# A change to a kernel

A Trainium2 kernel in raw Bass. Each change is traced through the code before it is run; then its result is given, and at the end why.

## The inputs

From the reference program:

~~~python
kernel_name = 'mk_gnn_preln_d1_gnn_r8_3109e3'
_drawn_inputs = setup_inputs
def setup_inputs(seed: int=0):
    np.random.seed(seed)
    _w = jnp.asarray
    def _rec_inputs():
        import jax
        import jax.numpy as jnp
        _gk = jax.random.key(seed)
        x = -0.0003713 + 1 * jax.random.normal(jax.random.fold_in(_gk, 1), (6250, 256), jnp.float32)
        _s = jax.random.randint(jax.random.fold_in(_gk, 2), (100000,), 0, 6250, jnp.int32)
        _d = jax.random.randint(jax.random.fold_in(_gk, 3), (100000,), 0, 6250, jnp.int32)
        _loop = jnp.arange(6250, dtype=jnp.int32)
        src = jnp.concatenate([_s, _d, _loop])
        dst = jnp.concatenate([_d, _s, _loop])
        _o = jnp.argsort(dst, stable=True)
        src = src[_o]
        dst = dst[_o]
        edge_attr_65 = 0.000166551 + 1.00014 * jax.random.normal(jax.random.fold_in(_gk, 11), (206250, 65), jnp.float32)
        return (x, src, dst, edge_attr_65)
    x, src, dst, edge_attr_65 = _rec_inputs()
    def _L0_gnn_setup():
        import jax, jax.numpy as jnp
        import numpy as np
        N_NODES = 6250
        N_EDGES = 100000
        D = 256
        F_EDGE = 64
        LN_EPS = 1e-05
        key = jax.random.key(seed)
        ks = jax.random.split(key, 12)
        s = 0.05
        return {'x': jax.random.normal(ks[0], (N_NODES, D), jnp.float32), 'edge_index': jax.random.randint(ks[1], (2, N_EDGES), 0, N_NODES, jnp.int64), 'edge_attr': jax.random.normal(ks[2], (N_EDGES, F_EDGE + 1), jnp.float32), 'W_e1': jax.random.normal(ks[3], (D, F_EDGE), jnp.float32) * s, 'b_e1': jnp.zeros((D,), jnp.float32), 'W_e2': jax.random.normal(ks[4], (D, D), jnp.float32) * s, 'b_e2': jnp.zeros((D,), jnp.float32), 'W_le': jax.random.normal(ks[5], (D, D), jnp.float32) * s, 'b_le': jnp.zeros((D,), jnp.float32), 'W_g1': jax.random.normal(ks[6], (D, D), jnp.float32) * s, 'b_g1': jnp.zeros((D,), jnp.float32), 'ln_g': jnp.ones((D,), jnp.float32), 'ln_b': jnp.zeros((D,), jnp.float32), 'W_g2': jax.random.normal(ks[7], (D, D), jnp.float32) * s, 'b_g2': jnp.zeros((D,), jnp.float32)}
    _L0_gnn_all = _L0_gnn_setup()
    _L0_gnn_in = {k: v for k, v in _L0_gnn_all.items() if k in ('W_e1', 'b_e1', 'W_e2', 'b_e2', 'W_le', 'b_le', 'W_g1', 'b_g1', 'ln_g', 'ln_b', 'W_g2', 'b_g2')}
    del _L0_gnn_all
    return {'x': x, 'src': src, 'dst': dst, 'edge_attr_65': edge_attr_65, 'L0_gnn_W_e1': _L0_gnn_in['W_e1'], 'L0_gnn_b_e1': _L0_gnn_in['b_e1'], 'L0_gnn_W_e2': _L0_gnn_in['W_e2'], 'L0_gnn_b_e2': _L0_gnn_in['b_e2'], 'L0_gnn_W_le': _L0_gnn_in['W_le'], 'L0_gnn_b_le': _L0_gnn_in['b_le'], 'L0_gnn_W_g1': _L0_gnn_in['W_g1'], 'L0_gnn_b_g1': _L0_gnn_in['b_g1'], 'L0_gnn_ln_g': _L0_gnn_in['ln_g'], 'L0_gnn_ln_b': _L0_gnn_in['ln_b'], 'L0_gnn_W_g2': _L0_gnn_in['W_g2'], 'L0_gnn_b_g2': _L0_gnn_in['b_g2']}
def setup_inputs(seed=0):
    import zlib
    import numpy as np
    out = dict(_drawn_inputs(seed))
    spreads = {'L0_gnn_b_e1': (0.0, 2.0),
     'L0_gnn_b_e2': (0.0, 0.445),
     'L0_gnn_b_le': (0.0, 0.1),
     'L0_gnn_b_g1': (0.0, 2.0),
     'L0_gnn_ln_g': (1.0, 0.2),
     'L0_gnn_ln_b': (0.0, 0.1),
     'L0_gnn_b_g2': (0.0, 0.1)}
    factors = {'edge_attr_65': 4.079, 'L0_gnn_W_e1': 4.893}
    for name, (base, spread) in spreads.items():
        noise = np.random.default_rng([zlib.crc32(name.encode()), seed]).standard_normal(out[name].shape)
        drawn = base * np.exp(spread * noise) if base else spread * noise
        out[name] = jnp.asarray(drawn.astype(out[name].dtype))
    for name, factor in factors.items():
        out[name] = (out[name] * factor).astype(out[name].dtype)
    return out
~~~

## The kernel

This version passes the check below. Parts that the changes do not touch are left out, as marked.

~~~python
import concourse.bass as bass
from concourse import mybir
from contextlib import ExitStack
F32 = mybir.dt.float32
F32R = mybir.dt.float32r
I32 = mybir.dt.int32
ALU = mybir.AluOpType
ACT = mybir.ActivationFunctionType
AX = mybir.AxisListType
N = 6250
E = 206250
D = 256
F = 64
EPS = 1e-05
P = 128
NT = 49
NP = NT * P
LAST = N - (NT - 1) * P
ST = 125
NS = E // ST
TILES = (E + P - 1) // P
FULL = E // P
TAIL = E - FULL * P
UNITS = TILES // 4
GU = 7
GROUPS = (UNITS + GU - 1) // GU
GE = GU * 4 * P
TOP = NP - P
NR = 3
NX = 4
NW = 1
NM = 4
FUSE = 7
SPLIT = 9
EDGES = 1
LATE = 8
FIRST = 8
ASIDE = 4
COUNT = 12
OWN = 9
HOLD = 2
NXT = 3
TILE_AFTER = {g: 6 * ((g - 3) // GU) + (g - 3) % GU for g in range(3, GROUPS) if (g - 3) % GU < GU - 1}
NEED = 8
NODE_GROUPS = [(4 * g, min(4, NT - 4 * g)) for g in range((NT + 3) // 4)]
def gnn(nc, x, src, dst, src_m, dst_m, pol_m, pol, first, attrT, W_e1T, b_e1, b_e1r, W_e2, b_e2, W_leT, b_le,
        W_g1T, b_g1, ln_g, ln_b, W_g2T, b_g2, out):
    ctx = ExitStack()
    with ctx:
        tables = nc.dram_tensor("gather_table", [NP, D], F32, kind="Internal").ap()
        aggd = nc.dram_tensor("aggregate_table", [NP + P, D], F32, kind="Internal").ap()
        def sb(name, shape, dt=F32, c=ctx):
            return c.enter_context(nc.sbuf_tensor(name, shape, dt))
        def sem(name, c=ctx):
            return c.enter_context(nc.semaphore(name))
        bank = [ctx.enter_context(nc.psum_tensor(f"bank{i}", [P, 512], F32)) for i in range(8)]
# ... lines 57 to 59 left out
        aggT = sb("aggT", [P, 2, NP])
# ... lines 61 to 64 left out
        g1r = sb("g1r", [P, D], F32R)
        g2r = sb("g2r", [P, D], F32R)
        onr = sb("onr", [P, P], F32R)
# ... lines 68 to 77 left out
        ble = sb("ble", [P, D])
        lng = sb("lng", [P, 2])
        lnb = sb("lnb", [P, 2])
        wg1 = sb("wg1", [P, 2, D])
        wg2 = sb("wg2", [P, 2, D])
# ... lines 83 to 85 left out
        def setup(c):
            we2 = sb("we2", [P, 2, D], F32, c)
            wle = sb("wle", [P, 2, D], F32, c)
            btmp = sb("btmp", [P, D], F32, c)
# ... lines 90 to 100 left out
            s_w = sem("s_w", c)
            s_i = sem("s_i", c)
# ... lines 103 to 127 left out
            def weights(eng):
                for dst_ap, src_ap in loads:
                    eng.dma_start(dst_ap, src_ap).then_inc(s_w, 16)
            def indices(eng):
                eng.wait_ge(s_z, 3)
                for dst_ap, src_ap in edges:
                    eng.dma_start(dst_ap, src_ap).then_inc(s_i, 16)
            def gpsimd(eng):
                eng.memset(dst_i[:, FULL:TILES], 2 * NP).then_inc(s_z, 1)
                eng.memset(sidx[:, FULL:TILES], 0).then_inc(s_z, 1)
                eng.memset(gt[:, FULL:TILES], 0.0).then_inc(s_z, 1)
                eng.memset(ones[:, :], 1.0).then_inc(s_m, 1)
                eng.memset(onr[:, :].bitcast(F32), 1.0).then_inc(s_m, 1)
                eng.memset(c2r[:, :].bitcast(F32), 0.0).then_inc(s_m, 1)
                eng.memset(g1r[:, :].bitcast(F32), 0.0).then_inc(s_m, 1)
                eng.memset(g2r[:, :].bitcast(F32), 0.0).then_inc(s_m, 1)
                eng.memset(w1r[:, 1, :].bitcast(F32), 0.0).then_inc(s_m, 1)
                eng.iota(iota_i[:, :], pattern=[[1, P]], base=0, channel_multiplier=0).then_inc(s_io, 1)
# ... lines 146 to 149 left out
            def fuse(eng):
                eng.wait_ge(s_w, 16 * len(loads))
                for k in range(2):
                    for m in range(2):
                        eng.matmul(bank[0][:, D * k:D * k + D], we2[:, m, P * k:P * k + P], wle[:, m, :],
                                   start=(m == 0), stop=(m == 1))
                for m in range(2):
                    last = eng.matmul(bank[1][:, 0:D], be2[:, m:m + 1].broadcast_to([P, P]), wle[:, m, :],
                                      start=(m == 0), stop=(m == 1))
                last.then_inc(s_c, 1)
            def count_bad(eng):
                eng.wait_ge(s_bad, 1)
                eng.wait_ge(s_m, 6)
                eng.matmul(bank[6][0:1, D:D + 1], bad[:, 0:1], ones[:, 0:1], start=True, stop=True).then_inc(s_f, 1)
            n = [0]
            def link(eng, ins):
                n[0] += 1
                ins.then_inc(s_v, 1)
                eng.wait_ge(s_v, n[0])
            def vector(eng):
                eng.wait_ge(s_io, 2)
                eng.tensor_copy(iota[:, :], iota_i[:, :])
                yield
                eng.wait_ge(s_w, 16 * len(loads))
                eng.wait_ge(s_m, 6)
                eng.tensor_copy(w1r[0:F, 0, :], w1[0:F, :])
# ... lines 176 to 180 left out
                eng.tensor_tensor(w1r[32:33, 1, :], btmp[32:33, :], btmr[32:33, :].bitcast(F32),
                                  ALU.subtract).then_inc(s_wt, 1)
                yield
                eng.wait_ge(s_c, 1)
# ... lines 185 to 190 left out
                eng.tensor_tensor(wcr[:, 1, :, :], wc[:, :, :], wcr[:, 0, :, :].bitcast(F32),
                                  ALU.subtract).then_inc(s_wt, 1)
                yield
            def slots_and_gates(eng):
                w = 4 * GU
                m = FULL // w
                sv = slot[:, 0:m * w].rearrange("p (g k) -> p g k", k=w)
                bv = base[:, 0:m].rearrange("p (g k) -> p g k", k=1).broadcast_to([P, m, w])
                eng.wait_ge(s_i, 16 * len(edges))
                eng.tensor_copy(base[:, :], first_i[:, :])
                link(eng, eng.tensor_copy(slot[:, :], dst_i[:, :]))
# ... lines 202 to 211 left out
                yield
            def aside(eng):
                eng.memset(low2[:, :], 0.0)
                eng.tensor_copy(need[:, 3:GROUPS], need_i[:, :, :].rearrange("p a b -> p (a b)")[:, 0:GROUPS - 3])
                yield
                link(eng, eng.tensor_copy(g1r[0:1, :], bg1[:, :]))
                eng.tensor_tensor(g1r[32:33, :], bg1[:, :], g1r[0:1, :].bitcast(F32), ALU.subtract)
                yield
                link(eng, eng.tensor_copy(g2r[0:1, :], bg2[:, :]))
                eng.tensor_tensor(g2r[32:33, :], bg2[:, :], g2r[0:1, :].bitcast(F32), ALU.subtract).then_inc(s_gb, 1)
                yield
                eng.tensor_reduce(low2[:, 0:1], slot[:, 0:FULL], axis=AX.X, op=ALU.max)
# ... lines 224 to 229 left out
                eng.tensor_copy(low2[0:TAIL, 2:3], slot[0:TAIL, FULL:TILES])
                link(eng, eng.tensor_copy(low2[0:TAIL, 3:4], slot[0:TAIL, FULL:TILES]))
                yield
                link(eng, eng.tensor_scalar(low2[:, 0:4:2], low2[:, 0:4:2], 0.0, None, ALU.is_gt))
                eng.tensor_scalar(low2[:, 4:5], low2[:, 4:5], 0.0, None, ALU.is_lt)
                link(eng, eng.tensor_scalar(low2[:, 1:4:2], low2[:, 1:4:2], float(1 - P), None, ALU.is_lt))
                eng.tensor_reduce(bad[:, 0:1], low2[:, :], axis=AX.X, op=ALU.max).then_inc(s_bad, 1)
                yield
            def flag(eng):
                eng.wait_ge(s_f, 1)
                eng.tensor_copy(flag_i[:, :], bank[6][0:1, D:D + 1]).then_inc(s_fl, 1)
            return {"weights": weights, "indices": indices, "gpsimd": gpsimd, "fuse": fuse, "count_bad": count_bad,
                    "vector": vector, "edges": slots_and_gates, "aside": aside, "flag": flag, "s_i": s_i, "n_i": 16 * len(edges), "s_w": s_w,
                    "n_w": 16 * len(loads)}
        s_x = [sem(f"s_x{i}") for i in range(len(NODE_GROUPS))]
        def nodes(c, tag, s_o1, s_o, again, cx):
            h = sb(f"h{tag}", [P, 2, 4, D], F32, c)
            nb = sb(f"nb{tag}", [P, NT], F32, c)
            x_sb = sb(f"x_sb{tag}", [P, NT, D], F32, cx)
            G = len(NODE_GROUPS)
            s_z = sem(f"s_z{tag}", c)
            s_bl = sem(f"s_bl{tag}", c)
            s_st = sem(f"s_st{tag}", c)
            s_ag = sem(f"s_ag{tag}", c)
            s_sq = sem(f"s_sq{tag}", c)
# ... lines 255 to 261 left out
            def loads(eng):
                for g, (t, n) in enumerate(NODE_GROUPS[:-1]):
                    eng.dma_start(x_sb[:, t:t + n, :],
                                  x[t * P:(t + n) * P, :].rearrange("(t p) d -> p t d", p=P)).then_inc(s_x[g], 16)
                    if g == 0:
                        eng.dma_start(ble[:, :], b_le[None, :].broadcast_to([P, D])).then_inc(s_bl, 16)
                eng.wait_ge(s_z, 1)
                eng.dma_start(x_sb[0:LAST, NT - 1, :], x[(NT - 1) * P:N, :]).then_inc(s_x[-1], 16)
            def stores(eng):
                for g, (t, n) in enumerate(NODE_GROUPS):
                    eng.wait_ge(s_hb, g + 1)
                    eng.dma_start(tables[t * P:(t + n) * P, :].rearrange("(t p) d -> p t d", p=P),
                                  x_sb[:, t:t + n, :]).then_inc(s_o1 if g < FIRST else s_o, 16)
                    yield g
            def vector(eng):
                eng.memset(x_sb[96:P, NT - 1, :], 0.0).then_inc(s_z, 1)
                def finish_group(g):
                    t, n = NODE_GROUPS[g]
                    eng.wait_ge(s_sq, g + 1)
                    eng.reciprocal(rs[:, t:t + n], rs[:, t:t + n]).then_inc(s_rs, 1)
                    eng.wait_ge(s_rs, g + 1)
                    eng.scalar_tensor_tensor(out=nb[:, t:t + n], in0=mv[:, t:t + n, 0], scalar=-1.0,
                                             in1=rs[:, t:t + n], op0=ALU.mult, op1=ALU.mult).then_inc(s_n, 1)
# ... lines 285 to 301 left out
                def evacuate(g):
                    t, n = NODE_GROUPS[g]
                    eng.wait_ge(s_t, g + 1)
                    for k in range(2):
                        last = eng.copy(aggT[:, k, t * P:(t + n) * P], bank[4 + 2 * (g % 2) + k][:, 0:n * P])
                    last.then_inc(s_e, 1)
                eng.wait_ge(s_id, 3)
                def root(g):
                    t, n = NODE_GROUPS[g]
                    eng.wait_ge(s_ag, g + 1)
                    eng.activation(rs[:, t:t + n], mv[:, t:t + n, 1], ACT.Sqrt, bias=eps[:, 0:1]).then_inc(s_sq, 1)
# ... lines 313 to 344 left out
            def tensor(eng):
                eng.wait_ge(s_id, 3)
                for g, (t, n) in enumerate(NODE_GROUPS):
                    eng.wait_ge(s_h, g + 1)
                    if g >= 2:
                        eng.wait_ge(s_e, g - 1)
                    for j in range(n):
                        for k in range(2):
                            last = eng.transpose(bank[4 + 2 * (g % 2) + k][:, j * P:j * P + P],
                                                 h[:, g % 2, j, k * P:k * P + P], ident[:, :])
                    last.then_inc(s_t, 1)
                    yield g
# ... lines 357 to 360 left out
        s_wg = sem("s_wg")
        s_wt = sem("s_wt")
        s_sl = sem("s_sl")
        s_gb = sem("s_gb")
# ... lines 365 to 375 left out
        def part(u):
            return raw[:, (u // 2) % NR, 512 * (u % 2):512 * (u % 2) + 512]
        def loaded(eng, u):
            eng.wait_ge(r_load[(u // 2) % NR], 32 * ((u // 2) // NR + 1))
        def load_raw(eng, n):
            w = min(1024, E - 1024 * n)
            for r in (0, F):
                eng.dma_start(raw[r:r + F, n % NR, 0:w], attrT[1:1 + F, 1024 * n:1024 * n + w]).then_inc(r_load[n % NR], 16)
        def raw_high(eng, u):
            loaded(eng, u)
            if u >= NM:
                eng.wait_ge(r_l1, 2 * (u - NM) + 2)
            eng.copy(rhi[:, u % NM, :], part(u)).then_inc(r_rh, 1)
        def raw_low(eng, u):
            loaded(eng, u)
            eng.wait_ge(r_rh, u + 1)
            eng.tensor_tensor(rlo[F:P, u % NM, :], part(u)[F:P], rhi[F:P, u % NM, :].bitcast(F32),
                              ALU.subtract).then_inc(r_rl, 1)
        def nodes_again():
            with ExitStack() as c:
# ... lines 396 to 399 left out
                def _(eng):
                    eng.wait_ge(n_o, 16 * NT)
                    b["loads"](eng)
                    for _ in b["stores"](eng):
                        pass
                    eng.wait_ge(s_ob, 16 * len(NODE_GROUPS))
                @block.scalar
                def _(eng):
                    for _ in b["scalar"](eng):
                        pass
                @block.gpsimd
                def _(eng):
                    for _ in b["gpsimd"](eng):
                        pass
                @block.tensor
                def _(eng):
                    for _ in b["tensor"](eng):
                        pass
                @block.vector
                def _(eng):
                    eng.wait_ge(n_o, 16 * NT)
                    for _ in b["vector"](eng):
                        pass
        def edge_path():
            with ExitStack() as c:
# ... lines 425 to 436 left out
                hn = sb("hn", [P, 2, D], F32, c)
                rt = sb("rt", [P, 2, 2, P], F32, c)
                hx = sb("hx", [P, NX, 4, D], F32, c)
                away = b["h"][:, 1, :, :].rearrange("p (a b) (c d) -> p a (b c) d", a=2, c=2)
# ... lines 441 to 450 left out
                r_sg = sem("r_sg", c)
                r_ev = sem("r_ev", c)
                n_x = [sem(f"n_x{i}", c) for i in range(NXT)]
                n_up = sem("n_up", c)
                n_st = sem("n_st", c)
                n_ag = sem("n_ag", c)
                n_sq = sem("n_sq", c)
                n_rs = sem("n_rs", c)
                n_hn = sem("n_hn", c)
                n_tu = sem("n_tu", c)
                n_rt = sem("n_rt", c)
                n_dn = sem("n_dn", c)
                n_y = sem("n_y", c)
                r_tr = sem("r_tr", c)
                r_ad = sem("r_ad", c)
                LA = [bank[0], bank[1]]
                LB = [bank[2], bank[3], bank[4], bank[5]]
                SG = [bank[6], bank[7]]
                def after(t):
                    return min(GU * (t // 6) + t % 6 + 3, GROUPS - 1)
                def home(t):
                    return LA[0] if t == NT - 1 else SG[after(t) % 2]
                def rows(t):
                    return LAST if t == NT - 1 else P
                def seeds(u):
                    return u - 1 + u // 2
                block = c.enter_context(nc.Block())
                @block.sync
                def _(eng):
                    def x_load(t):
                        if t >= NXT:
                            eng.wait_ge(n_o, 16 * (t - NXT + 1))
                        eng.dma_start(xt[0:rows(t), t % NXT, :], x[t * P:t * P + rows(t), :]).then_inc(n_x[t % NXT], 16)
                    def store(t):
                        eng.wait_ge(n_y, t + 1)
                        eng.dma_start(out[t * P:t * P + rows(t), :], xt[0:rows(t), t % NXT, :]).then_inc(n_o, 16)
                    b["loads"](eng)
                    a["weights"](eng)
                    load_raw(eng, 0)
                    for g in b["stores"](eng):
                        if g == EDGES:
                            a["indices"](eng)
                        if g == LATE:
                            load_raw(eng, 1)
                    load_raw(eng, 2)
                    eng.dma_start(wg1[:, :, :], W_g1T.rearrange("(k p) n -> p k n", p=P)).then_inc(s_wg, 16)
                    eng.dma_start(wg2[:, :, :], W_g2T.rearrange("(k p) n -> p k n", p=P)).then_inc(s_wg, 16)
                    eng.wait_ge(s_o1, 16 * FIRST)
                    for t in range(NXT):
                        x_load(t)
                    place = {(GU * g + 23) // 2: t for g, t in TILE_AFTER.items()}
                    done = 0
                    for n in range(NR, (UNITS + 1) // 2):
                        eng.wait_ge(r_rl, 2 * (n - NR) + 2)
                        load_raw(eng, n)
                        if n in place:
                            done = place[n] + 1
                            if done >= 2:
                                x_load(done + 1)
                            store(done - 1)
                    for t in range(done, NT):
                        if t >= 1 and t + 2 < NT:
                            x_load(t + 2)
                        store(t)
                @block.gpsimd
                def _(eng):
                    a["gpsimd"](eng)
                    for _ in b["gpsimd"](eng):
                        pass
                    eng.wait_ge(a["s_i"], a["n_i"])
                    eng.wait_ge(s_o1, 16 * FIRST)
                    eng.wait_ge(s_oa, 16 * (len(NODE_GROUPS) - FIRST))
                    for u in range(UNITS):
                        if u >= NX and u % NW == 0:
                            eng.wait_ge(r_t, 2 * (u + NW - 1 - NX) + 2)
                        for j in range(4):
# ... lines 527 to 531 left out
                def _(eng):
                    def hidden_high(u):
                        if u >= 2:
                            eng.wait_ge(r_l2, 2 * (u - 2) + 2)
                        for k in range(2):
                            eng.wait_ge(r_l1, 2 * u + k + 1)
                            eng.activation(hh[:, u % 2, k, :], LA[k][:, :], ACT.Relu).then_inc(r_hh, 1)
                    def seed(u):
                        eng.wait_ge(r_ml, 2 * (u - 2) + 2)
                        for q in range(u % 2, 2):
                            eng.copy(LB[(2 * u + q) % 4][:, :].rearrange("p (j n) -> p j n", j=2),
                                     c2[:, :].rearrange("p (a n) -> p a n", a=1).broadcast_to([P, 2, D])).then_inc(r_sd, 1)
                    def message_high(u, q):
                        if u >= 2:
                            eng.wait_ge(r_sg, u - 1)
                        eng.wait_ge(r_t, 2 * u + q + 1)
                        eng.activation(mh[:, u % 2, 2 * q:2 * q + 2, :],
                                       LB[(2 * u + q) % 4][:, :].rearrange("p (j n) -> p j n", j=2),
                                       ACT.Relu).then_inc(r_mh, 1)
                    def onehot(u):
                        if u >= 2:
                            eng.wait_ge(r_oh, u - 1)
                        for j in range(4):
                            t = 4 * u + j
                            last = eng.activation(away[:, u % 2, j, :], iota[:, :], ACT.Abs, bias=slot[:, t:t + 1])
                        last.then_inc(r_aw, 1)
                    def onehot_end(u):
                        eng.wait_ge(r_aw, u + 1)
                        if u >= 3:
                            eng.wait_ge(r_sg, u - 2)
                        eng.activation(oh[:, u % 3, :, :], away[:, u % 2, :, :], ACT.Relu, bias=1.0,
                                       scale=-1.0).then_inc(r_oh, 1)
                    def window_out(g):
                        eng.wait_ge(r_sg, min(GU * g + GU, UNITS))
                        if g >= 2:
                            eng.wait_ge(r_tr, g - 1)
                        eng.copy(agw[:, g % 2, :], SG[g % 2][:, 0:D]).then_inc(r_ev, 1)
                    def root(t):
                        eng.wait_ge(n_ag, t + 1)
                        eng.activation(rs[:, t:t + 1], mv[:, t:t + 1, 1], ACT.Sqrt, bias=eps[:, 0:1]).then_inc(n_sq, 1)
                    def lift(t):
                        eng.wait_ge(n_tu, t + 1)
                        if t == 0:
                            eng.wait_ge(a["s_w"], a["n_w"])
                        if t >= 2:
                            eng.wait_ge(n_dn, t - 1)
                        for k in range(2):
                            last = eng.activation(rt[:, t % 2, k, :], home(t)[:, D + k * P:D + k * P + P], ACT.Relu,
                                                  bias=lnb[:, k:k + 1], scale=lng[:, k:k + 1])
                        last.then_inc(n_rt, 1)
# ... lines 582 to 589 left out
                    eng.wait_ge(s_sl, 1)
                    eng.wait_ge(b["s_hb"], len(NODE_GROUPS) - 1)
                    onehot(0)
                    onehot_end(0)
                    raw_high(eng, 2)
                    eng.wait_ge(s_wt, 2)
                    for u in range(UNITS):
                        if u + 1 < UNITS:
# ... lines 598 to 623 left out
                def _(eng):
                    def hidden_low(u):
                        if u >= 2:
                            eng.wait_ge(r_l2, 2 * (u - 2) + 2)
                        for k in range(2):
                            eng.wait_ge(r_hh, 2 * u + k + 1)
                            eng.scalar_tensor_tensor(out=hl[:, u % 2, k, :], in0=LA[k][:, :], scalar=0.0,
                                                     in1=hh[:, u % 2, k, :].bitcast(F32),
                                                     op0=ALU.max, op1=ALU.subtract).then_inc(r_hl, 1)
                    def total(u, q):
                        eng.wait_ge(r_l2, 2 * u + q + 1)
                        for j in range(2):
                            t = 4 * u + 2 * q + j
                            eng.wait_ge(r_hx[t % (4 * NX)], 16 * (t // (4 * NX) + 1))
                            b = LB[(2 * u + q) % 4][:, D * j:D * j + D]
                            last = eng.scalar_tensor_tensor(out=b, in0=b, scalar=gt[:, t:t + 1],
                                                            in1=hx[:, u % NX, 2 * q + j, :],
                                                            op0=ALU.mult, op1=ALU.add)
                        last.then_inc(r_t, 1)
                    def message_low(u):
                        if u >= 2:
                            eng.wait_ge(r_sg, u - 1)
                        for q in range(2):
                            eng.wait_ge(r_mh, 2 * u + q + 1)
                            eng.scalar_tensor_tensor(out=ml[:, u % 2, 2 * q:2 * q + 2, :],
                                                     in0=LB[(2 * u + q) % 4][:, :].rearrange("p (j n) -> p j n", j=2),
                                                     scalar=0.0,
                                                     in1=mh[:, u % 2, 2 * q:2 * q + 2, :].bitcast(F32),
                                                     op0=ALU.max, op1=ALU.subtract).then_inc(r_ml, 1)
                    def window_add(g):
                        b0 = eng.value_load(base_i[0:1, g:g + 1], min_val=0, max_val=TOP)
                        eng.wait_ge(r_tr, g + 1)
                        if g == 0:
                            eng.wait_ge(b["s_e"], len(NODE_GROUPS))
                        if g >= 1:
                            eng.wait_ge(r_ad, g)
                        to = aggT[:, :, bass.ds(b0, P)]
                        eng.tensor_tensor(to, to, SG[g % 2][:, D:D + 2 * P].rearrange("p (k n) -> p k n", k=2),
                                          ALU.add).then_inc(r_ad, 1)
                    def stats(t):
                        eng.wait_ge(n_up, t + 1)
                        eng.bn_stats(st[:, t, :], home(t)[:, 0:D]).then_inc(n_st, 1)
                    def moments(t):
                        eng.wait_ge(n_st, t + 1)
                        eng.bn_aggr(mv[:, t, :], st[:, t, :]).then_inc(n_ag, 1)
                    def invert(t):
                        eng.wait_ge(n_sq, t + 1)
                        eng.reciprocal(rs[:, t:t + 1], rs[:, t:t + 1]).then_inc(n_rs, 1)
                    def norm(t):
                        eng.wait_ge(n_rs, t + 1)
                        if t >= 2:
                            eng.wait_ge(n_tu, t - 1)
                        eng.tensor_scalar(hn[:, t % 2, :], home(t)[:, 0:D], mv[:, t, 0:1], rs[:, t:t + 1],
                                          ALU.subtract, ALU.mult).then_inc(n_hn, 1)
                    def finish(t):
                        eng.wait_ge(n_dn, t + 1)
                        eng.wait_ge(n_x[t % NXT], 16 * (t // NXT + 1))
                        r = rows(t)
                        eng.tensor_tensor(xt[0:r, t % NXT, :], home(t)[0:r, 0:D], xt[0:r, t % NXT, :],
                                          ALU.add).then_inc(n_y, 1)
                    eng.memset(rlo[0:F, :, :].bitcast(F32), 1.0).then_inc(r_one, 1)
                    own = a["vector"](eng)
                    for step in b["vector"](eng):
                        if OWN <= step < OWN + 3:
                            next(own)
                    for _ in own:
                        pass
                    raw_low(eng, 0)
                    raw_low(eng, 1)
                    own = a["edges"](eng)
                    next(own)
                    next(own)
                    aside = a["aside"](eng)
                    hidden_low(0)
                    for _ in own:
                        pass
                    raw_low(eng, 2)
                    for u in range(UNITS):
                        t = TILE_AFTER.get(u // GU - 1)
                        if u + 1 < UNITS:
                            hidden_low(u + 1)
                        if u % GU == 4 and t is not None:
                            stats(t)
                        if u % GU == 5 and t is not None:
                            norm(t)
                        total(u, 0)
                        if u % GU == 4 and t is not None:
                            moments(t)
                        total(u, 1)
                        if u % GU == 0 and u // GU - 2 in TILE_AFTER:
                            finish(TILE_AFTER[u // GU - 2])
                        if u + 3 < UNITS:
                            raw_low(eng, u + 3)
                        message_low(u)
                        if u % GU == 4 and t is not None:
                            invert(t)
                        if u % GU == 1 and u >= GU:
                            window_add(u // GU - 1)
                        if u >= ASIDE:
                            next(aside, None)
                        if u == COUNT + 1:
                            a["flag"](eng)
                    stats(NT - 3)
                    moments(NT - 3)
                    window_add(GROUPS - 1)
                    invert(NT - 3)
                    norm(NT - 3)
                    for t in (NT - 2, NT - 1):
                        stats(t)
                        moments(t)
                    for t in (NT - 2, NT - 1):
                        invert(t)
                        norm(t)
                    finish(NT - 3)
                    finish(NT - 2)
                    finish(NT - 1)
                @block.tensor
                def _(eng):
                    c2w = c2r[:, :].rearrange("p (a n) -> p a n", a=1).broadcast_to([P, 2, D])
                    def first_layer(u):
                        eng.wait_ge(r_rl, u + 1)
                        if u == 0:
                            eng.wait_ge(r_one, 1)
                            eng.wait_ge(s_wt, 1)
                        for k in range(2):
                            if u >= 1:
                                eng.wait_ge(r_hl, 2 * (u - 1) + k + 1)
                            eng.matmul(LA[k][:, :], w1r[:, 0, k * P:k * P + P], rhi[:, u % NM, :], start=True, stop=False)
                            eng.matmul(LA[k][:, :], w1r[:, 1, k * P:k * P + P], rlo[:, u % NM, :],
                                       start=False, stop=True).then_inc(r_l1, 1)
                    def second_layer(u):
                        eng.wait_ge(r_hh, 2 * u + 2)
                        eng.wait_ge(r_hl, 2 * u + 2)
                        if u == 0:
                            eng.wait_ge(s_wt, 2)
                        if u == 1:
                            eng.wait_ge(b["s_e"], len(NODE_GROUPS))
                        for q in range(2):
                            seeded = u >= 2 and (q == 1 or u % 2 == 0)
                            if seeded:
                                eng.wait_ge(r_sd, seeds(u) - 1 + q)
# ... lines 765 to 779 left out
                    def segment(u):
                        g = u // GU
                        eng.wait_ge(r_ml, 2 * u + 2)
                        eng.wait_ge(r_oh, u + 1)
                        if u % GU == 0 and g - 2 in TILE_AFTER:
                            eng.wait_ge(n_y, TILE_AFTER[g - 2] + 1)
                        elif u % GU == 0 and g >= 2:
                            eng.wait_ge(r_ad, g - 1)
                        if u == 2 * GU:
                            eng.wait_ge(s_fl, 1)
                        ends = u % GU == GU - 1 or u == UNITS - 1
                        for j in range(4):
                            for i in range(2):
                                last = eng.matmul(SG[g % 2][:, 0:D], oh[:, u % 3, j, :], mhl[:, u % 2, j, i, :],
                                                  start=(u % GU == 0 and j == 0 and i == 0), stop=(ends and j == 3 and i == 1))
                        last.then_inc(r_sg, 1)
                    def window_turn(g):
                        eng.wait_ge(r_ev, g + 1)
                        for k in range(2):
                            last = eng.transpose(SG[g % 2][:, D + k * P:D + k * P + P], agw[:, g % 2, k * P:k * P + P], ident[:, :])
                        last.then_inc(r_tr, 1)
                    def up(t, k):
                        if k == 0:
                            if t == 0:
                                eng.wait_ge(s_wg, 32)
                                eng.wait_ge(s_gb, 1)
                            eng.wait_ge(r_ad, after(t) + 1)
                            eng.matmul(home(t)[:, 0:D], onr[:, :], g1r[:, :], start=True, stop=False)
                        last = eng.matmul(home(t)[:, 0:D], aggT[:, k, t * P:t * P + P], wg1[:, k, :], start=False, stop=(k == 1))
                        if k == 1:
                            last.then_inc(n_up, 1)
                    def turn(t):
                        eng.wait_ge(n_hn, t + 1)
                        for k in range(2):
                            last = eng.transpose(home(t)[:, D + k * P:D + k * P + P], hn[:, t % 2, k * P:k * P + P], ident[:, :])
                        last.then_inc(n_tu, 1)
                    def down(t, k):
                        if k == 0:
                            eng.wait_ge(n_rt, t + 1)
                            eng.matmul(home(t)[:, 0:D], onr[:, :], g2r[:, :], start=True, stop=False)
                        last = eng.matmul(home(t)[:, 0:D], rt[:, t % 2, k, :], wg2[:, k, :], start=False, stop=(k == 1))
                        if k == 1:
                            last.then_inc(n_dn, 1)
                    for g in b["tensor"](eng):
                        if g == FUSE:
                            a["fuse"](eng)
                    first_layer(0)
                    for u in range(UNITS):
                        t = TILE_AFTER.get(u // GU - 1)
                        if u + 1 < UNITS:
                            first_layer(u + 1)
                        if u % GU == 0 and u // GU - 2 in TILE_AFTER:
                            down(TILE_AFTER[u // GU - 2], 1)
                        second_layer(u)
                        if u >= 1:
                            segment(u - 1)
                        if u % GU == 1 and u >= GU:
                            window_turn(u // GU - 1)
                        if u % GU == 2 and t is not None:
                            up(t, 0)
                        if u % GU == 3 and t is not None:
                            up(t, 1)
                        if u % GU == 5 and t is not None:
                            turn(t)
                        if u % GU == 6 and t is not None:
                            down(t, 0)
                        if u == COUNT:
                            a["count_bad"](eng)
                    segment(UNITS - 1)
                    window_turn(GROUPS - 1)
                    turn(NT - 3)
                    for t in (NT - 2, NT - 1):
                        up(t, 0)
# ... lines 853 to 860 left out
        def general_path(tag):
            with ExitStack() as c:
# ... lines 863 to 890 left out
                with nc.Block() as block:
                    @block.vector
                    def _(eng):
                        eng.memset(zz[:, :, :], 0.0).then_inc(s0, 1)
                        eng.wait_ge(s2, 1)
                        eng.tensor_copy(tr[:, :], tr_i[:, :])
                    @block.gpsimd
                    def _(eng):
                        eng.memset(low[:, :], 1.0).then_inc(s1, 1)
                        eng.iota(tr_i[:, :], pattern=[[0, 1]], base=NP, channel_multiplier=1).then_inc(s2, 1)
                        eng.wait_ge(s1, 1)
                        eng.affine_select(out=low[:, :], in_=low[:, :], compare_op=ALU.is_gt, fill=0.0,
                                          base=0, pattern=[[-1, P]], channel_multiplier=1)
                    @block.sync
                    def _(eng):
                        eng.wait_ge(s0, 1)
                        for t in range(0, NT + 1, 2):
                            eng.dma_start(aggd[t * P:(t + 2) * P, :].rearrange("(t p) d -> p t d", p=P),
                                          zz[:, :, :]).then_inc(s3, 16)
                        eng.wait_ge(s3, 16 * len(range(0, NT + 1, 2)))
                sl = sem(f"s_l{tag}", c)
                sg = sem(f"s_ga{tag}", c)
# ... lines 913 to 921 left out
                with nc.Fori(0, NS) as i:
                    with nc.Block() as block:
                        @block.sync
                        def _(eng):
                            for s in every:
                                eng.sem_clear(s)
                        @block.gpsimd
                        def _(eng):
                            eng.dma_reset(range(sg.num, sg.num + 1))
                            eng.dma_reset(range(s_sc.num, s_sc.num + 1))
                            eng.sem_clear(sg)
                            eng.sem_clear(s_sc)
                    with nc.Block() as block:
                        @block.sync
                        def _(eng):
                            e0 = i * ST
                            eng.dma_start(raw[:, :], attrT[1:1 + F, bass.ds(e0, ST)]).then_inc(sl, 16)
                            eng.dma_start(pl[:, :], pol[bass.ds(e0, ST)][:, None]).then_inc(sl, 16)
                            eng.dma_start(si[:, :], src[bass.ds(e0, ST)][:, None]).then_inc(sl, 16)
                            eng.dma_start(di[:, :], dst[bass.ds(e0, ST)][:, None]).then_inc(sl, 16)
                            eng.dma_start(dbi[:, :], dst[bass.ds(e0, ST)][None, :].broadcast_to([ST, ST])).then_inc(sl, 16)
                        @block.gpsimd
                        def _(eng):
                            eng.wait_ge(sl, 80)
                            eng.indirect_dma_start(out=hx[:, :], out_offset=None, in_=tables,
                                                   in_offset=bass.IndirectOffsetOnAxis(ap=si[:, 0:1], axis=0)).then_inc(sg, 16)
                            eng.wait_ge(s_ss, 1)
                            eng.indirect_dma_start(out=aggd,
                                                   out_offset=bass.IndirectOffsetOnAxis(ap=ti[:, 0:1], axis=0),
                                                   in_=ssum[:, :], in_offset=None, compute_op=ALU.add).then_inc(s_sc, 16)
                            eng.wait_ge(s_sc, 16)
                        @block.tensor
                        def _(eng):
                            eng.wait_ge(sl, 80)
                            for k in range(2):
                                last = eng.matmul(bank[k][:, 0:ST], w1[0:F, k * P:k * P + P], raw[:, :], start=True, stop=True)
                            last.then_inc(s_l1, 1)
                            eng.wait_ge(s_hid, 1)
                            for k in range(2):
                                eng.matmul(bank[2][0:ST, 0:D], hid[:, k, :], wc[:, k, :], start=(k == 0), stop=False)
                            eng.matmul(bank[2][0:ST, 0:D], ones[0:1, 0:ST], c2[0:1, :], start=False, stop=True).then_inc(s_l2, 1)
                            eng.wait_ge(s_ms, 1)
                            eng.matmul(bank[3][0:ST, 0:D], eq[:, :], msr[:, :], start=True, stop=True).then_inc(s_sum, 1)
                        @block.scalar
                        def _(eng):
                            eng.wait_ge(s_l1, 1)
                            for k in range(2):
                                last = eng.activation(hid[:, k, :], bank[k][:, 0:ST], ACT.Relu, bias=b1[:, k:k + 1])
                            last.then_inc(s_hid, 1)
# ... lines 971 to 973 left out
                            def link(ins):
                                n[0] += 1
                                ins.then_inc(s_v, 1)
                                eng.wait_ge(s_v, n[0])
# ... lines 978 to 1002 left out
                    def _(eng):
                        for t in range(NT):
                            if t >= 2:
                                eng.wait_ge(s_at, t - 1)
                            eng.dma_start(ag[:, t % 2, :], aggd[t * P:(t + 1) * P, :]).then_inc(s_al[t % 2], 16)
                    @block.tensor
                    def _(eng):
                        for t in range(NT):
                            eng.wait_ge(s_al[t % 2], 16 * (t // 2 + 1))
                            if t >= 2:
                                eng.wait_ge(s_ad, t - 1)
                            for k in range(2):
                                last = eng.transpose(bank[t % 2][:, k * P:k * P + P], ag[:, t % 2, k * P:k * P + P], ident[:, :])
                            last.then_inc(s_at, 1)
                    @block.vector
                    def _(eng):
                        for t in range(NT):
                            eng.wait_ge(s_at, t + 1)
                            to = aggT[:, :, t * P:(t + 1) * P]
                            eng.tensor_tensor(to, bank[t % 2][:, 0:2 * P].rearrange("p (k n) -> p k n", k=2), to,
                                              ALU.add).then_inc(s_ad, 1)
        def node_update():
            with ExitStack() as c:
# ... lines 1026 to 1040 left out
                def rows(t):
                    return LAST if t == NT - 1 else P
                @block.sync
                def _(eng):
                    for t in range(NT):
                        r = rows(t)
                        if t >= 1:
                            eng.wait_ge(u_o, 16 * t)
                        eng.dma_start(xt[0:r, :], x[t * P:t * P + r, :]).then_inc(u_x, 16)
                        eng.wait_ge(u_y, t + 1)
                        eng.dma_start(out[t * P:t * P + r, :], xt[0:r, :]).then_inc(u_o, 16)
                    eng.wait_ge(u_o, 16 * NT)
                @block.tensor
                def _(eng):
                    for t in range(NT):
# ... lines 1056 to 1059 left out
                        eng.matmul(bank[0][:, 0:D], aggT[:, 1, t * P:t * P + P], wg1[:, 1, :], start=False,
                                   stop=True).then_inc(u_up, 1)
                        eng.wait_ge(u_hn, t + 1)
                        if t >= 1:
# ... lines 1064 to 1071 left out
                        eng.matmul(bank[2][:, 0:D], rt[:, 0, :], wg2[:, 0, :], start=False, stop=False)
                        eng.matmul(bank[2][:, 0:D], rt[:, 1, :], wg2[:, 1, :], start=False, stop=True).then_inc(u_dn, 1)
                @block.scalar
                def _(eng):
                    for t in range(NT):
                        eng.wait_ge(u_ag, t + 1)
                        eng.activation(rs[:, t:t + 1], mv[:, t:t + 1, 1], ACT.Sqrt, bias=eps[:, 0:1]).then_inc(u_sq, 1)
                        eng.wait_ge(u_tu, t + 1)
                        if t >= 1:
                            eng.wait_ge(u_dn, t)
                        for k in range(2):
                            last = eng.activation(rt[:, k, :], bank[1][:, k * P:k * P + P], ACT.Relu,
                                                  bias=lnb[:, k:k + 1], scale=lng[:, k:k + 1])
                        last.then_inc(u_rt, 1)
# ... lines 1086 to 1103 left out
        def stored():
            with nc.Block() as block:
                @block.sync
                def _(eng):
                    eng.wait_ge(n_o, 16 * NT)
# ... lines 1109 to 1116 left out
def kernel(**inputs):
# ... lines 1118 to 1138 left out
    for name, a in data:
        a = _np.ascontiguousarray(a)
        arrays[f"in_{name}"] = a
        args.append(nc.dram_tensor(f"in_{name}", a.shape, _mybir.dt.from_np(a.dtype), kind="ExternalInput").ap())
    o = nc.dram_tensor("out_0", (N, D), _mybir.dt.float32, kind="ExternalOutput").ap()
# ... lines 1144 to 1147 left out
~~~

## The check

Each version is built for the chip and then run in the instruction-level simulator with its race detector on. The run must end, and the outputs must be finite and agree with the reference within bounds. A version can fail by a data race, a semaphore race, a deadlock, NaN or inf, wrong values, a read of memory that it has not written, or a refusal by the build. The simulator fills memory that was never written with NaN and refuses most reads of bytes that still belong to an earlier tile.

## Change 1, to the kernel above

~~~diff
--- before.py
+++ after.py
@@ -239,7 +239,7 @@
                 eng.wait_ge(s_f, 1)
                 eng.tensor_copy(flag_i[:, :], bank[6][0:1, D:D + 1]).then_inc(s_fl, 1)
             return {"weights": weights, "indices": indices, "gpsimd": gpsimd, "fuse": fuse, "count_bad": count_bad,
-                    "vector": vector, "edges": slots_and_gates, "aside": aside, "flag": flag, "s_i": s_i, "n_i": 16 * len(edges), "s_w": s_w,
+                    "vector": vector, "edges": slots_and_gates, "aside": aside, "flag": flag, "s_i": s_i, "n_i": 16 * len(edges), "s_w": s_w, "btmp": btmp,
                     "n_w": 16 * len(loads)}
         s_x = [sem(f"s_x{i}") for i in range(len(NODE_GROUPS))]
         def nodes(c, tag, s_o1, s_o, again, cx):
@@ -460,6 +460,8 @@
                 n_tu = sem("n_tu", c)
                 n_rt = sem("n_rt", c)
                 n_dn = sem("n_dn", c)
+                n_s1 = sem("n_s1", c)
+                n_s2 = sem("n_s2", c)
                 n_y = sem("n_y", c)
                 r_tr = sem("r_tr", c)
                 r_ad = sem("r_ad", c)
@@ -495,6 +497,9 @@
                     load_raw(eng, 2)
                     eng.dma_start(wg1[:, :, :], W_g1T.rearrange("(k p) n -> p k n", p=P)).then_inc(s_wg, 16)
                     eng.dma_start(wg2[:, :, :], W_g2T.rearrange("(k p) n -> p k n", p=P)).then_inc(s_wg, 16)
+                    eng.wait_ge(s_wt, 1)
+                    eng.dma_start(ble[:, :], b_g1[None, :].broadcast_to([P, D])).then_inc(s_wg, 16)
+                    eng.dma_start(a["btmp"][:, :], b_g2[None, :].broadcast_to([P, D])).then_inc(s_wg, 16)
                     eng.wait_ge(s_o1, 16 * FIRST)
                     for t in range(NXT):
                         x_load(t)
@@ -675,6 +680,13 @@
                             eng.wait_ge(n_tu, t - 1)
                         eng.tensor_scalar(hn[:, t % 2, :], home(t)[:, 0:D], mv[:, t, 0:1], rs[:, t:t + 1],
                                           ALU.subtract, ALU.mult).then_inc(n_hn, 1)
+                    def seed_up(t):
+                        if t == 0:
+                            eng.wait_ge(s_wg, 64)
+                        eng.wait_ge(r_ev, after(t) + 1)
+                        eng.tensor_copy(home(t)[:, 0:D], ble[:, :]).then_inc(n_s1, 1)
+                    def seed_down(t):
+                        eng.tensor_copy(home(t)[:, 0:D], a["btmp"][:, :]).then_inc(n_s2, 1)
                     def finish(t):
                         eng.wait_ge(n_dn, t + 1)
                         eng.wait_ge(n_x[t % NXT], 16 * (t // NXT + 1))
@@ -702,6 +714,8 @@
                         t = TILE_AFTER.get(u // GU - 1)
                         if u + 1 < UNITS:
                             hidden_low(u + 1)
+                        if u % GU == 2 and t is not None:
+                            seed_up(t)
                         if u % GU == 4 and t is not None:
                             stats(t)
                         if u % GU == 5 and t is not None:
@@ -715,6 +729,8 @@
                         if u + 3 < UNITS:
                             raw_low(eng, u + 3)
                         message_low(u)
+                        if u % GU == 5 and t is not None:
+                            seed_down(t)
                         if u % GU == 4 and t is not None:
                             invert(t)
                         if u % GU == 1 and u >= GU:
@@ -725,15 +741,19 @@
                             a["flag"](eng)
                     stats(NT - 3)
                     moments(NT - 3)
+                    seed_up(NT - 2)
+                    seed_up(NT - 1)
                     window_add(GROUPS - 1)
                     invert(NT - 3)
                     norm(NT - 3)
+                    seed_down(NT - 3)
                     for t in (NT - 2, NT - 1):
                         stats(t)
                         moments(t)
                     for t in (NT - 2, NT - 1):
                         invert(t)
                         norm(t)
+                        seed_down(t)
                     finish(NT - 3)
                     finish(NT - 2)
                     finish(NT - 1)
@@ -801,11 +821,11 @@
                     def up(t, k):
                         if k == 0:
                             if t == 0:
-                                eng.wait_ge(s_wg, 32)
-                                eng.wait_ge(s_gb, 1)
+                                eng.wait_ge(s_wg, 64)
                             eng.wait_ge(r_ad, after(t) + 1)
-                            eng.matmul(home(t)[:, 0:D], onr[:, :], g1r[:, :], start=True, stop=False)
-                        last = eng.matmul(home(t)[:, 0:D], aggT[:, k, t * P:t * P + P], wg1[:, k, :], start=False, stop=(k == 1))
+                            eng.wait_ge(n_s1, t + 1)
+                        last = eng.matmul(home(t)[:, 0:D], aggT[:, k, t * P:t * P + P], wg1[:, k, :], start=False, stop=(k == 1),
+                                          skip_group_check=True)
                         if k == 1:
                             last.then_inc(n_up, 1)
                     def turn(t):
@@ -816,8 +836,9 @@
                     def down(t, k):
                         if k == 0:
                             eng.wait_ge(n_rt, t + 1)
-                            eng.matmul(home(t)[:, 0:D], onr[:, :], g2r[:, :], start=True, stop=False)
-                        last = eng.matmul(home(t)[:, 0:D], rt[:, t % 2, k, :], wg2[:, k, :], start=False, stop=(k == 1))
+                            eng.wait_ge(n_s2, t + 1)
+                        last = eng.matmul(home(t)[:, 0:D], rt[:, t % 2, k, :], wg2[:, k, :], start=False, stop=(k == 1),
+                                          skip_group_check=True)
                         if k == 1:
                             last.then_inc(n_dn, 1)
                     for g in b["tensor"](eng):
~~~

### Trace

1. The hunks in order.
- The setup dictionary exports `btmp`, an SBUF tile [P, D].
- New semaphores `n_s1` and `n_s2`.
- Sync: after the `wg1`/`wg2` loads, a wait `s_wt >= 1`, then DMAs of `b_g1` into `ble` and `b_g2` into `btmp`, both on `s_wg`.
- Vector: `seed_up(t)` copies `ble` to `home(t)[:, 0:D]`; `seed_down(t)` copies `btmp` there.
- Vector loop: `seed_up` at `u % GU == 2`, `seed_down` at `u % GU == 5` after `message_low`.
- Vector tail: `seed_up(NT - 2)` and `seed_up(NT - 1)` before `window_add(GROUPS - 1)`, and `seed_down` after each `norm`.
- Tensor: `up` and `down` lose their bias matmuls with `start=True` and wait for `n_s1`/`n_s2`. Every remaining matmul has `start=False`. The `s_gb` wait goes, and the `s_wg` threshold becomes 64.

2. Constants. TILES = 1612, UNITS = 403, GROUPS = 58. The last unit, 402, is 57*7 + 3. In the loop `u // GU - 1` reaches 56, and TILE_AFTER[56] = 6*7 + 4 = 46, so tile 46 is seeded at u = 401 and has `up` at 401 and 402. Its `stats` comes in the tail. Tiles 47 and 48 are tail only. after(46) = 56, after(47) = 57, after(48) = min(59, 57) = 57. Homes: bank 6 for 46, bank 7 for 47, bank 0 for 48.

3. Are the new DMA destinations free? Sync issues them after all of `b["stores"]`, which waits `s_hb` up to the last group, and after `s_wt >= 1`. The printed last read of `btmp` is `eng.tensor_tensor(w1r[32:33, 1, :], btmp[32:33, :], ...)`, which makes the first `s_wt` increment. Lines 185 to 190, and the readers of `ble`, are left out, so a later read of `btmp` or `ble` cannot be settled; nothing is charged to it. Both are SBUF tiles of 128 rows with broadcast sources, which are legal.

4. Is `s_wg` sound? It carries four DMAs, total 64. `seed_up(0)` and `up(0, 0)` both wait for 64, the full total, so no partial count can satisfy them. No cycle arises: `s_wt` 1 comes from the Vector prologue, which needs `s_w` and the node groups, all issued earlier by sync. The lost `s_gb` wait guarded `g1r` and `g2r`, which the changed matmuls no longer read.

5. Order of `seed_up` in the loop, tile 0, g = 3. At u = 29 (29 % 7 == 1) Vector runs `window_add(3)`, which waits `r_tr >= 4`, so the transposes into bank 7 are complete. At u = 30 `seed_up(0)` follows on Vector. `up(0, 0)` waits `n_s1 >= 1`. Scalar's `window_out(3)` read is ended by `r_ev >= 4`. For tile 0 no engine shares bank 7 with the seed. The middle trips have the same pattern. This place is ordered.

6. Order of `seed_up` in the tail. `seed_up(47)` writes `home(47)[:, 0:D]`, bank 7 columns 0 to 255, after `eng.wait_ge(r_ev, after(t) + 1)`, that is `r_ev >= 58`. Tensor's `window_turn(57)` has `eng.wait_ge(r_ev, g + 1)`, also 58, then transposes into `SG[1][:, D + k * P:...]`, bank 7 columns 256 to 511. The Vector wait on `r_tr >= 58` is in `window_add(57)`, which is now after the seed. One increment by Scalar releases both writers, and nothing orders a Vector write against a TensorE write in one bank and the same quadrants. The Trainium skill's PSUM page says that such a pair collides even on disjoint columns, and that the guard must be by bank and quadrant.

7. Order of `seed_down` against `turn`. In the tail, Vector runs `norm(46)`, which increments `n_hn` to 47, then at once `seed_down(46)` into bank 6 columns 0 to 255. That function contains no wait. Tensor's `turn(46)` waits `n_hn >= 47` and writes bank 6 columns 256 to 511. Again one event releases both. The first need for an order is `down`, which waits `n_s2` and `n_rt`; that orders matmul after seed, but not seed against transpose. Scalar's `lift(46)`, reading `home(t)[:, D + k * P:...]` after `n_tu`, is unordered with the seed as well.

8. Does the loop close this for tile 0? At u = 33, `norm(0)` comes first, then `total`, `raw_low`, `message_low(33)`, then `seed_down(0)`. `message_low` waits `r_mh >= 68`, which follows `r_t` and `r_l2` of unit 33. Tensor places `turn(0)` after `second_layer(33)` and `segment(32)`, so `r_l2` for unit 33 says nothing about the transposes. `n_tu` is not waited for before the seed. The pair in bank 7 is unordered here too, so it is first met near u = 33, well before the tail.

9. Is that pair ordered in the base? The bias matmul sat in `down` on Tensor, behind `turn` in the same queue and behind `n_rt`, so Scalar had finished as well. The change moves that write to Vector and drops both orders.

10. Now the values. The first matmul of `segment` in a group has `start=True`, clearing the bank's bits, and the group sets bits on columns 0 to 255. Then `window_turn` writes columns 256 to 511. If those fp32 transposes carry the first flag, they clear the whole bank, `up(t, 0)` finds the bits of 0 to 255 clear and overwrites the seed, and `b_g1` (spread 2.0) is lost. The same holds for `turn` before `down` and `b_g2`. If they carry none, the bits stay set and the seed is added. The printed `transpose` calls do not show the flag. The Trainium skill states that Vector writes never change the bits and that only a zero seed is safe, so this is a second fault of likely kind F.

11. For tile 48 in bank 0, `first_layer` left bits set on all columns in its last group (512 wide), so `up(48, 0)` would add. That tile may come out right in `up` while the others do not.

12. Could a hang come first? `n_s1` rises once per tile, in order 0 to 48, and `up` for tile t needs t + 1; in the tail both seeds precede the wait on `r_tr`, and `r_ev` 58 depends on `segment(402)`, which waits on neither. `n_s2` rises before `down`. No cycle is seen in the printed lines.

13. Weighing. Steps 7 and 8 show Vector and Tensor writing one bank after a common `n_hn` release with nothing between them, and step 6 adds another in the tail; no schedule supplies the missing order. It is met at tile 0, before any output comparison. The lost bias of step 10 ranks second, because values are compared only at the end. The forecast is a race report on a PSUM bank.

Verdict before the run: it fails with a data race (chance of passing: 3 in 100).

### Result

The version failed with a data race.

~~~text
PsumBankConflict: PSUM bank conflict (core 0): DVE WRITE(bank7) and the earlier PE WRITE(bank7) both use PSUM bank 7, partitions 0-31, and nothing orders them: the earlier instruction is PE instruction #1357 and engine DVE is only synchronized with PE instructions through #1347.
Prior Instruction I-29582 :  PE Matmult out=[dt.float32@bank7_set+384:[[512, 128], [1, 128]]] in=[dt.float32@ident_set:[[128, 128], [1, 128]], dt.float32@hn_set+128:[[512, 128], [1, 128]]] start_tensor_calc=True stop_tensor_calc=True is_transpose=True tile_size=(128, 128) tile_position=(0, 0)  update:S[n_tu]++1
Current Instruction I-17819 : DVE TensorCopy out=[dt.float32@bank7_set:[[512, 128], [1, 256]]] in=[dt.float32@btmp_set:[[256, 128], [1, 256]]]  update:S[n_s2]++1
~~~

## Trying a fix

Steps 7 and 8: in the message, the PE write at `bank7_set+384` with `n_tu` is `turn(0)`'s second transpose; the DVE copy of `btmp` with `n_s2` is `seed_down(0)`. Steps 6 and 10 require more than a wait, so both biases are added after their matmul groups.

~~~diff
--- before.py
+++ after.py
@@ -667,5 +667,9 @@
                                           ALU.add).then_inc(r_ad, 1)
                     def stats(t):
+                        if t == 0:
+                            eng.wait_ge(s_wg, 64)
                         eng.wait_ge(n_up, t + 1)
+                        eng.tensor_tensor(home(t)[:, 0:D], home(t)[:, 0:D], ble[:, :], ALU.add).then_inc(n_s1, 1)
+                        eng.wait_ge(n_s1, t + 1)
                         eng.bn_stats(st[:, t, :], home(t)[:, 0:D]).then_inc(n_st, 1)
                     def moments(t):
@@ -681,13 +685,8 @@
                         eng.tensor_scalar(hn[:, t % 2, :], home(t)[:, 0:D], mv[:, t, 0:1], rs[:, t:t + 1],
                                           ALU.subtract, ALU.mult).then_inc(n_hn, 1)
-                    def seed_up(t):
-                        if t == 0:
-                            eng.wait_ge(s_wg, 64)
-                        eng.wait_ge(r_ev, after(t) + 1)
-                        eng.tensor_copy(home(t)[:, 0:D], ble[:, :]).then_inc(n_s1, 1)
-                    def seed_down(t):
-                        eng.tensor_copy(home(t)[:, 0:D], a["btmp"][:, :]).then_inc(n_s2, 1)
                     def finish(t):
                         eng.wait_ge(n_dn, t + 1)
+                        eng.tensor_tensor(home(t)[:, 0:D], home(t)[:, 0:D], a["btmp"][:, :], ALU.add).then_inc(n_s2, 1)
+                        eng.wait_ge(n_s2, t + 1)
                         eng.wait_ge(n_x[t % NXT], 16 * (t // NXT + 1))
                         r = rows(t)
@@ -715,6 +714,4 @@
                         if u + 1 < UNITS:
                             hidden_low(u + 1)
-                        if u % GU == 2 and t is not None:
-                            seed_up(t)
                         if u % GU == 4 and t is not None:
                             stats(t)
@@ -730,6 +727,4 @@
                             raw_low(eng, u + 3)
                         message_low(u)
-                        if u % GU == 5 and t is not None:
-                            seed_down(t)
                         if u % GU == 4 and t is not None:
                             invert(t)
@@ -742,10 +737,7 @@
                     stats(NT - 3)
                     moments(NT - 3)
-                    seed_up(NT - 2)
-                    seed_up(NT - 1)
                     window_add(GROUPS - 1)
                     invert(NT - 3)
                     norm(NT - 3)
-                    seed_down(NT - 3)
                     for t in (NT - 2, NT - 1):
                         stats(t)
@@ -754,5 +746,4 @@
                         invert(t)
                         norm(t)
-                        seed_down(t)
                     finish(NT - 3)
                     finish(NT - 2)
@@ -824,7 +815,5 @@
                                 eng.wait_ge(s_wg, 64)
                             eng.wait_ge(r_ad, after(t) + 1)
-                            eng.wait_ge(n_s1, t + 1)
-                        last = eng.matmul(home(t)[:, 0:D], aggT[:, k, t * P:t * P + P], wg1[:, k, :], start=False, stop=(k == 1),
-                                          skip_group_check=True)
+                        last = eng.matmul(home(t)[:, 0:D], aggT[:, k, t * P:t * P + P], wg1[:, k, :], start=(k == 0), stop=(k == 1))
                         if k == 1:
                             last.then_inc(n_up, 1)
@@ -837,7 +826,5 @@
                         if k == 0:
                             eng.wait_ge(n_rt, t + 1)
-                            eng.wait_ge(n_s2, t + 1)
-                        last = eng.matmul(home(t)[:, 0:D], rt[:, t % 2, k, :], wg2[:, k, :], start=False, stop=(k == 1),
-                                          skip_group_check=True)
+                        last = eng.matmul(home(t)[:, 0:D], rt[:, t % 2, k, :], wg2[:, k, :], start=(k == 0), stop=(k == 1))
                         if k == 1:
                             last.then_inc(n_dn, 1)
~~~

Each Vector bias write now follows `n_up` or `n_dn`, and TensorE next touches that bank only after `n_hn` or `n_y`. `start=(k == 0)` makes the result independent of old bits, and `n_s1` and `n_s2` order the add before its reader. No wait moves earlier, so no cycle appears. The remaining risk is a left-out use of `ble` or `btmp`, or a left-out tail line that relies on a seed. Chance of passing: 86 in 100.

The patched version passed the check.

The pass confirms that the unordered bank accesses are gone and the values agree; the patched version was not run on a chip. The patch cures the fault and keeps both biases off TensorE, but gives up seeding before accumulation. "Steps 6 and 10 require more than a wait" is false for step 6: a wait on `r_tr` before the seed would order that pair. The run did not test the two adds separately.

## Why change 1 failed

The rule that decides the case is the PSUM page's: two engines that touch one bank and quadrant need an order, even on disjoint columns. Before the change, the bias matmul in `down` had it from the Tensor queue, behind `turn`, and from `n_rt`, behind `lift`.

A chip can be harmed: the page measures `PSUM_COLLISION` and dropped Vector writes when such accesses overlap. The overlap itself was not run on a chip.

The trace in hindsight. The forecast was right on the race. Step 8 decided it, with tile 0 near u = 33; step 9 names what had protected the bank. The failing run ended before the tail race of step 6 could show. Step 10 left the transposes' flag open; the message prints `start_tensor_calc=True` on one, so by the PSUM page they clear the bank's bits and the seeds would be overwritten, except the `up` seed of tile 48, which no transpose in bank 0 precedes (step 11). That value fault was not run on its own. The patched version avoids it because each bias is added only after the last matmul of its group, and the group's first matmul overwrites what its own columns held. Step 3 rested on left-out readers of `ble` and `btmp`, and step 12 on printed lines only.

To carry over. When a PSUM bias moves from a matmul to a Vector copy, check that the copy is ordered against every Tensor and Scalar access to that bank in the same quadrants, other columns included. Check also that the bits of the seeded elements are set when the accumulation starts: a matmul or an fp32 transpose with the start flag clears the bits of the whole bank in the quadrants it writes, and sets only those of its own columns.
